# A change to a kernel

A Trainium2 kernel in raw Bass. Each change is traced through the code before it is run; then its result is given, and at the end why.

## The inputs

From the reference program:

~~~python
kernel_name = 'mk_prb_d2_jaxref_r8_b1ba3b'
~~~

The reference program's inputs, by name, type and shape:

~~~text
L0_attn_x: float32 [8, 512, 128]
L0_attn_Wq: float32 [128, 128]
L0_attn_bq: float32 [128]
L0_attn_Wk: float32 [128, 128]
L0_attn_bk: float32 [128]
L0_attn_Wv: float32 [128, 128]
L0_attn_bv: float32 [128]
L0_attn_Wo: float32 [128, 128]
L0_attn_bo: float32 [128]
L0_ffn_ln_w: float32 [128]
L0_ffn_Wg: float32 [128, 8]
L0_ffn_bg: float32 [8]
L0_ffn_W1a: float32 [8, 128, 512]
L0_ffn_b1a: float32 [8, 512]
L0_ffn_W1b: float32 [8, 128, 512]
L0_ffn_b1b: float32 [8, 512]
L0_ffn_W2: float32 [8, 512, 128]
L0_ffn_b2: float32 [8, 128]
L1_attn_Wq: float32 [128, 128]
L1_attn_bq: float32 [128]
L1_attn_Wdown: float32 [128, 32]
L1_attn_bdown: float32 [32]
L1_attn_Wup: float32 [32, 256]
L1_attn_bup: float32 [256]
L1_attn_Wout: float32 [128, 128]
L1_attn_bout: float32 [128]
L1_ffn_w_gate: float32 [352, 128]
L1_ffn_w_up: float32 [352, 128]
L1_ffn_w_down: float32 [128, 352]
~~~

## The kernel

This version passes the check below. Parts that the changes do not touch are left out, as marked.

~~~python
from contextlib import ExitStack, contextmanager
import concourse.bass as bass
from concourse import mybir
FP32, BF16, FP32R, I32 = mybir.dt.float32, mybir.dt.bfloat16, mybir.dt.float32r, mybir.dt.int32
ACT, ALU, AX = mybir.ActivationFunctionType, mybir.AluOpType, mybir.AxisListType
B, T, F, H, D = 8, 512, 128, 16, 8
P = 128
TT = T // P
NT = B * TT
TOK = B * T
E, FF = 8, 512
FT = FF // P
LAT = 32
I = 352
IT = [(0, 128), (128, 128), (256, 96)]
BLK = 16
# ... lines 17 to 24 left out
def pipelined(eng, n, unroll, head, tail, step):
# ... lines 26 to 31 left out
    if rounds:
        with eng.Fori(0, rounds) as r:
            for k in range(unroll):
                at = head + k
# ... lines 36 to 47 left out
def build(nc, a, out, upto=9):
# ... lines 49 to 57 left out
    with ctx:
# ... lines 59 to 85 left out
        ps = ctx.enter_context(nc.psum_tensor("ps", [P, 8, 512], FP32))
# ... lines 87 to 94 left out
        def prep(l, v_all, xn_tok, xf_hi=None, xf_lo=None):
            with stage() as (st, sem):
# ... lines 97 to 144 left out
                s_lat, s_latT, s_rot = s("latent_product"), s("latT_ready"), s("rotated_terms")
# ... lines 146 to 152 left out
                with nc.Block() as block:
# ... lines 154 to 175 left out
                    def _(act):
# ... lines 177 to 185 left out
                        def step(c, p, turn, edge):
                            late = edge is None or edge >= 2
# ... lines 188 to 443 left out
        def attention(l, v_all, wo_dram, bo_dram, scale):
            with stage() as (st, sem):
# ... lines 446 to 463 left out
                s_qk = [s(f"qk_loaded{p}") for p in range(2)]
# ... lines 465 to 468 left out
                s_sc, s_pr, s_av = s("scores_ready"), s("probs_ready"), s("values_applied")
                s_oa = s("output_evacuated")
                s_full, s_free = s("misc_bank_full"), s("misc_bank_free")
# ... lines 472 to 476 left out
                def misc(name, b, edge):
                    if edge == 0:
                        return 1 + FIRST_ORDER.index(name)
                    if edge == B:
                        return 6 + 8 * (B - 1) - 1 + ["TB", "OT", "WO"].index(name)
                    return (b - 1) * 8 + 6 + FULL_ORDER.index(name)
# ... lines 483 to 491 left out
                with nc.Block() as block:
                    @block.sync
                    def _(sp):
                        sp.dma_start(wo[:, :], wo_dram).then_inc(s_w, 16)
                        sp.dma_start(bo[:, :], bo_dram).then_inc(s_w, 16)
                        def load_qk(b, p):
                            for scr, halves in ((qscr[l], (QZ[:, p, 0], QZ[:, p, 1])), (kscr[l], (KS[:, p], KS[:, p]))):
                                src = scr[bass.ds(b, 1)].rearrange("b (pl hp g d) s t -> pl hp (b d s) g t", pl=2, hp=2, g=G)
                                for hp, dst in enumerate(halves):
                                    view = dst.rearrange("p (g pl) t -> p pl g t", pl=2)
                                    for pl in range(2):
                                        sp.dma_start(view[hp * KROWS:(hp + 1) * KROWS, pl], src[pl, hp]).then_inc(s_qk[p], 16)
                        def load_max(x, xp, g, p):
                            sp.wait_ge(s_m4, x + 1)
# ... lines 506 to 510 left out
                        sp.wait_ge(s_init, 2)
                        load_qk(0, 0)
                        load_max(0, 0, 0, 0)
                        def step(b, p, turn, edge):
                            for g in range(G):
# ... lines 516 to 518 left out
                                if g == 0 and edge != B - 1:
                                    if edge != 0:
                                        sp.wait_ge(s_sc, b * 64)
# ... lines 522 to 555 left out
                    def _(act):
                        def exps(b, p, edge, u):
                            if not (edge == 0 and u < 2):
                                act.wait_ge(s_av, b * 16 + (u - 1))
                            for j in range(J):
                                pos = 4 * u + j
                                act.wait_ge(s_sc, b * 64 + (pos + 1))
                                nc.scalar.activation(PR[:, u % 2, j, :], ps[:, pos % 3, :], ACT.Exp, scale=scale).then_inc(s_pr, 1)
                        def neg_max(x, xp, use, waits):
                            act.wait_ge(s_full, use + 1)
# ... lines 566 to 569 left out
                            act.sem_inc(s_free, 1)
                        def evacuate(b, half, edge):
                            act.wait_ge(s_av, b * 16 + 8 * (half + 1))
                            if edge != 0:
# ... lines 574 to 580 stand in the diff
                            nc.scalar.copy(oT[:, :], ps[:, MISC, :]).then_inc(s_oT, 1)
                            act.wait_ge(s_oT, b + 1)
                            act.sem_inc(s_free, 1)
                        neg_max(0, 0, 0, False)
                        def step(b, p, turn, edge):
                            for u in range(16):
                                exps(b, p, edge, u)
                                if u % 4 == 1 and not (edge == B - 1 and u == 13):
                                    g = u // 4
                                    neg_max(b * 4 + (g + 1), (g + 1) % 2, misc(f"m{u - 1}", b, edge),
# ... lines 591 to 593 left out
                                if u == 6 and edge != 0:
                                    out_T(b - 1, misc("OT", b, edge))
# ... lines 596 to 599 left out
                        out_T(B - 1, misc("OT", B, B))
                    @block.vector
                    def _(dve):
# ... lines 603 to 611 left out
                        def invert(b, half, use):
                            dve.wait_ge(s_full, use + 1)
                            nc.vector.reciprocal(rden[:, :, :], rows()[:, :, :, 8]).then_inc(s_rd, 1)
                        def normalise(b, half):
                            dve.wait_ge(s_rd, b * 2 + (half + 1))
                            dst = otok[:, :, :].rearrange("p i (j g d) -> p (i j) g d", g=G, d=D)[:, :, 2 * half:2 * half + 2, :]
                            nc.vector.tensor_tensor(dst, rows()[:, :, :, 0:8], rden[:, :, :].unsqueeze(3).to_broadcast([P, 16, 2, D]),
                                                    ALU.mult).then_inc(s_on, 1)
                        def release(b, half):
                            dve.wait_ge(s_on, b * 2 + (half + 1))
                            dve.sem_inc(s_free, 1)
                        def result(b, use):
                            dve.wait_ge(s_full, use + 1)
                            nc.vector.tensor_scalar(accT[:, span(b, T)], ps[:, MISC, :], bo[:, 0:1], None,
                                                    ALU.add).then_inc(s_free, 1)
# ... lines 627 to 634 left out
                        def step(b, p, turn, edge):
                            for u in range(16):
                                g = u // 4
                                if not (edge == B - 1 and g >= 2):
                                    if u % 4 == 0:
                                        dve.wait_ge(s_full, prev_m(b, edge, g) + 1)
                                for i in range(4):
                                    if not (edge == B - 1 and g >= 2):
                                        maxima(b, edge, g, u % 4, [i])
                                    if u == 8 and edge != 0 and i == 0:
                                        result(b - 1, misc("WO", b, edge))
                                    if u == 11 or u == 3 and edge != 0:
                                        of, half, use = (b, 0, "TA") if u == 11 else (b - 1, 1, "TB")
                                        if i == 0:
                                            invert(of, half, misc(use, b, edge))
# ... lines 650 to 654 left out
                        invert(B - 1, 1, misc("TB", B, B))
                        normalise(B - 1, 1)
                        release(B - 1, 1)
                        result(B - 1, misc("WO", B, B))
                    @block.tensor
                    def _(pe):
                        def heads(p, hp, slot, rows):
                            return QZ[0:rows, p, hp, slot, :], KS[0:rows, p, slot, :]
                        def max_products(b, p, turn, edge, g, u, which):
                            over, g2 = (g + 2) // 4, (g + 2) % 4
                            if g2 == 0 and u == 0 and 0 in which:
                                pe.wait_ge(s_qk[p ^ over], (turn(over) + 1) * QK_LOADS)
                            for i in which:
                                hp, pl, qt = i % 2, u // 2, 2 * (u % 2) + i // 2
                                k = 16 * (g + 2) + 4 * u + i
                                if not (edge == 0 and k < 2):
                                    pe.wait_ge(s_mxr, b * 64 + (k - 1))
                                q, kk = heads(p ^ over, hp, 2 * g2 + pl, 2 * KROWS)
                                nc.tensor.matmul(ps[:, SM + hp, :], q[:, qt * P:(qt + 1) * P], kk, start=True, stop=True
# ... lines 674 to 680 stand in the diff
                            if kt == 0 and 0 in which:
                                pe.wait_ge(s_mrow[g % 2], (b * 2 + (g // 2 + 1)) * M_LOADS)
                            for j in which:
                                pos = 4 * u + j
                                if pos >= 3:
                                    pe.wait_ge(s_pr, b * 64 + (pos - 2))
                                elif not first:
                                    pe.wait_ge(s_pr, (b - 1) * 64 + {0: 64, 1: 62, 2: 63}[pos])
# ... lines 689 to 691 left out
                        def apply_values(b, p, edge, u):
# ... lines 693 to 697 left out
                            pe.wait_ge(s_pr, b * 64 + 4 * (u + 1))
                            at = 9 if g % 2 == 0 else 0
                            for j in range(J):
                                last = nc.tensor.matmul(ps[32 * j:32 * j + 32, AVB + g // 2, :],
                                                        VA[:, p, kt * H + 4 * j + g, at:at + 32], PR[:, u % 2, j, :],
                                                        start=(g % 2 == 0 and kt == 0), stop=(g % 2 == 1 and kt == 3))
                            last.then_inc(s_av, 1)
                        def transpose_out(b, half, use):
                            pe.wait_ge(s_oa, b * 2 + (half + 1))
                            pe.wait_ge(s_free, use)
                            for i in range(TT):
                                last = nc.tensor.transpose(ps[:, MISC, i * P:(i + 1) * P], OA[:, half, i * P:(i + 1) * P], ident[:, :])
                            last.then_inc(s_full, 1)
                        def transpose_normalised(b, use):
                            pe.wait_ge(s_on, b * 2 + 2)
                            pe.wait_ge(s_free, use)
                            for i in range(TT):
                                last = nc.tensor.transpose(ps[:, MISC, i * P:(i + 1) * P], otok[:, i, :], ident[:, :])
                            last.then_inc(s_full, 1)
                        def project(b, use):
                            pe.wait_ge(s_oT, b + 1)
                            pe.wait_ge(s_free, use)
                            nc.tensor.matmul(ps[:, MISC, :], wo[:, :], oT[:, :], start=True, stop=True).then_inc(s_full, 1)
# ... lines 721 to 753 left out
        def experts(xf_hi, xf_lo):
            START = 8
            with stage() as (st, sem):
# ... lines 757 to 770 left out
                s_a, s_b, s_s, s_h = sem("a_product"), sem("b_product"), sem("silu_ready"), sem("hidden_ready")
                s_hi, s_lo, s_w2 = sem("hidden_high_ready"), sem("hidden_low_ready"), sem("w2_product")
                s_y, s_yt, s_ye = sem("y_evacuated"), sem("y_weighted"), sem("y_added")
# ... lines 774 to 783 left out
                with nc.Block() as block:
                    @block.sync
                    def _(sp):
                        def load(e, p):
                            for n, name in enumerate(("W1a", "W1b")):
                                sp.dma_start(raw[:, p, n, :], a[name][bass.ds(e, 1)].rearrange("e d f -> d (e f)")).then_inc(s_raw[p], 16)
                            sp.dma_start(raw[:, p, 2, :].rearrange("p (t d) -> p t d", d=F),
                                         a["W2"][bass.ds(e, 1)].rearrange("e (t p) d -> p (e t) d", p=P)).then_inc(s_raw[p], 16)
                            sp.dma_start(bias[:, p, :], a["b1"][bass.ds(e, 1)].rearrange("e p c -> p (e c)")).then_inc(s_raw[p], 16)
# ... lines 793 to 795 left out
                        def step(e, p, turn, edge):
                            if edge == E - 1:
                                return
                            sp.wait_ge(s_ye, e * B + START)
# ... lines 800 to 802 left out
                    def _(pool):
                        pool.sem_inc(s_yt, START)
# ... lines 805 to 860 left out
                    def _(dve):
# ... lines 862 to 865 left out
                        def hidden(u, ep, ft):
                            dve.wait_ge(s_s, u + 1 + START)
                            dve.wait_ge(s_b, u + 1 + START)
                            dve.wait_ge(s_lo, u - 1 + START)
                            nc.vector.scalar_tensor_tensor(h32[:, ft % 2, :], ps[:, B_BANK + ft % 2, :],
                                                           bias[:, ep, FT + ft:FT + ft + 1], act_a[:, ft % 2, :],
                                                           ALU.add, ALU.mult).then_inc(s_h, 1)
                        def prologue():
                            for x in (s_wlo, s_h, s_lo):
                                dve.sem_inc(x, START)
# ... lines 876 to 894 left out
                    def _(pe):
# ... lines 896 to 900 left out
                        def first_products(u, ep, c, ft):
                            pe.wait_ge(s_s, u - 1 + START)
                            at = slice(ft * P, ft * P + P)
# ... lines 904 to 906 left out
                            pe.wait_ge(s_h, u - 1 + START)
# ... lines 908 to 912 left out
                        def prologue():
                            for x in (s_a, s_b, s_w2):
                                pe.sem_inc(x, START)
# ... lines 916 to 918 left out
                        def unit(e, ep, turn, last, c, cp, ft, edge):
# ... lines 920 to 926 left out
                            if ft == 0:
                                pe.wait_ge(s_y, e * B + c - 1 + START)
# ... lines 929 to 931 left out
        def layer1():
            with stage() as (st, sem):
                def t(name, shape, dt=FP32):
                    return sb(f"{name}_1", shape, dt, st)
                IP = 3 * P
                NW = 9 * F // BLK
                NBX, NBH = F // BLK, I // BLK
                HH = H * H
                scale = 1.0 / D ** 0.5
# ... lines 941 to 965 left out
                gate = t("gate", [P, 2, I])
                h = t("h", [P, I])
                hs = t("hs", [P, 2, NBH])
                hsc = t("hsc", [P, 2, NBH])
                hw = t("hw", [P, 2, NBH, BLK])
                ht, hC = t("ht", [P, 2, NBH, BLK]), t("hC", [P, 2, NBH, BLK])
                hu = t("hu", [P, NBH, BLK])
                hq = t("hq", [P, 4, IP])
                hoT = t("hoT", [P, 2, 4, P])
# ... lines 975 to 977 left out
                prod = t("prod", [P, H * HH // 2])
                sc = t("sc", [P, 2, HH])
                pe_x = t("pe_x", [P, 4, HH])
                pv = t("pv", [P, 2, H * HH // 2])
                sh = t("sh", [P, 4, H])
                o = t("o", [P, F])
                on = t("on", [P, 4, F])
                oS = t("oS", [P, 2, TT, F])
# ... lines 986 to 991 left out
                s_xnS, s_xtr, s_xT = sem("xnS_ready"), sem("x_transposed"), sem("xT_ready")
                s_gu, s_sg, s_h = sem("gate_up_product"), sem("gate_silu"), sem("h_ready")
                s_hc, s_ht, s_hu, s_hq = sem("h_step"), sem("h_shifted"), sem("h_rounded"), sem("h_quantised")
                s_lat, s_latT, s_qkp, s_vp, s_v = sem("latent_product"), sem("latT_ready"), sem("qk_product"), sem("v_product"), sem("v_ready")
                s_rot, s_qk, s_pr, s_s, s_mx, s_sub = sem("rotary_terms"), sem("qk_ready"), sem("qk_multiplied"), sem("scores_ready"), sem("score_max"), sem("scores_shifted")
                s_e, s_pv, s_den, s_rd, s_o, s_on = sem("exp_ready"), sem("pv_multiplied"), sem("denominator"), sem("reciprocal"), sem("pv_summed"), sem("o_ready")
                s_htr, s_hoT, s_y, s_out1 = sem("ho_transposed"), sem("hoT_ready"), sem("y_product"), sem("out_ready")
# ... lines 999 to 1005 stand in the diff
                    return edge is None or edge - lag >= back
                def shifted(dve, wait, n0, src, absmax, scl, rec, v, e, shift, dst, nb, done, check=None):
                    k = [0]
                    def link(ins):
                        k[0] += 1
                        ins.then_inc(wait, 1)
                        dve.wait_ge(wait, n0 + k[0])
                    link(nc.vector.tensor_reduce(absmax, src, AX.X, ALU.max, apply_absolute_value=True))
                    if check:
                        check()
                    link(nc.vector.tensor_scalar(scl, absmax, 1.0 / 6.0, 1e-12, ALU.mult, ALU.max))
                    link(nc.vector.reciprocal(rec, scl))
                    link(nc.vector.scalar_tensor_tensor(v, src, HALF_ULP, rec.unsqueeze(2).to_broadcast([P, nb, BLK]), ALU.mult, ALU.mult))
                    link(nc.vector.tensor_scalar(e.bitcast(I32), v.bitcast(I32), 0x7F800000, None, ALU.bitwise_and))
                    link(nc.vector.tensor_scalar(shift, e, 1.0, 0.75 * 2 ** 23, ALU.max, ALU.mult))
                    nc.vector.tensor_tensor(dst, v, shift, ALU.add).then_inc(done, 1)
                with nc.Block() as block:
                    @block.sync
                    def _(sp):
                        sp.wait_ge(s_fr, 1)
                        flat = w[:, :, :].rearrange("p a b -> p (a b)")
                        for m, name in enumerate(("w_gate", "w_up")):
                            for k, (r0, rows) in enumerate(IT):
                                col = (3 * m + k) * F
                                sp.dma_start(flat[0:rows, col:col + F], a[name][r0:r0 + rows, :]).then_inc(s_w, 16)
                        sp.dma_start(flat[:, 6 * F:6 * F + I], a["w_down"]).then_inc(s_w, 16)
                        sp.wait_ge(s_fr, 2)
# ... lines 1033 to 1036 left out
                        for dst, src in loads:
                            sp.dma_start(dst, src).then_inc(s_aw, 16)
                        assert len(loads) == 10
                        def step(c, p, turn, edge):
                            sp.wait_ge(s_out1, (c + 1) * TT)
# ... lines 1042 to 1048 stand in the diff
                        nc.gpsimd.memset(hq[:, :, I:IP], 0.0).then_inc(s_hn, 1)
                        pool.wait_ge(s_hn, 2)
                        pool.wait_ge(s_var, 1)
                        nc.gpsimd.tensor_tensor(rstd, var, half_neg, ALU.pow).then_inc(s_rstd, 1)
                        def x_back(c, p, first=False):
# ... lines 1054 to 1058 left out
                            nc.gpsimd.tensor_tensor(xq[:, p, :, :].rearrange("p i (k c) -> p (i k) c", c=BLK), xu[:, :, :],
                                                    xsc[:, p, :].unsqueeze(2).to_broadcast([P, TT * NBX, BLK]), ALU.mult).then_inc(s_xq, 1)
                        def stage_xn(s, p, is_late):
                            if is_late:
                                pool.wait_ge(s_xtr, s - 1)
                            copy_by_one(xnS[:, p, :], xn_tok[:, bass.ds(s, 1), :].rearrange("p a f -> p (a f)")).then_inc(s_xnS, 1)
# ... lines 1065 to 1106 stand in the diff
                        nc.vector.memset(latT[LAT:LAT + 1, :, :], 1.0).then_inc(s_fr, 1)
                        nc.vector.memset(one[:, :], 1.0).then_inc(s_fr, 1)
                        me, m2e, mo, m2o = (stats[:, :, i] for i in (1, 2, 4, 5))
                        def moments(c, p, turn, edge):
# ... lines 1111 to 1119 left out
                        dve.wait_ge(s_st, NT)
                        row_variance(link, me, m2e, mo, m2o, mean, var, tmp_a, tmp_b, s_var)
                        dve.wait_ge(s_w, 16 * 7)
                        shifted(dve, s_wc, 0, w[:, :, :], wab[:, :], wsc[:, :], wrec[:, :], wv[:, :, :], wa[:, :, :], wt[:, :, :],
# ... lines 1124 to 1127 left out
                        nc.vector.tensor_tensor(wq[:, :, :], wv[:, :, :], wsc[:, :].unsqueeze(2).to_broadcast([P, NW, BLK]),
                                                ALU.mult).then_inc(s_wq, 1)
                        dve.wait_ge(s_rstd, 1)
                        def normalise(c, p, turn, edge):
                            if edge is None or edge >= 1:
                                dve.wait_ge(s_xn, c)
                            nc.vector.tensor_tensor(xc[:, :, :], x_tok[:, span(c, TT), :],
                                                    mean[:, span(c, TT)].unsqueeze(2).to_broadcast([P, TT, F]),
                                                    ALU.subtract).then_inc(s_xcd, 1)
                            dve.wait_ge(s_xcd, c + 1)
                            nc.vector.tensor_tensor(xn_tok[:, span(c, TT), :], xc[:, :, :],
                                                    rstd[:, span(c, TT)].unsqueeze(2).to_broadcast([P, TT, F]),
                                                    ALU.mult).then_inc(s_xn, 1)
                        pipelined(dve, B, 2, 2, 0, normalise)
                        dve.wait_ge(s_xn, B)
                        def x_quant(c, p, is_late, first=False):
                            def check():
                                if not first:
                                    dve.wait_ge(s_xt, c)
                                if is_late:
                                    dve.wait_ge(s_xq, c - 1)
                            shifted(dve, s_xc, c * LINKS, xn_tok[:, span(c, TT), :].rearrange("p i (k c) -> p (i k) c", c=BLK),
                                    xs[:, 0, :], xsc[:, p, :], xs[:, 1, :], xw[:, 0, :, :], xw[:, 1, :, :],
# ... lines 1151 to 1161 stand in the diff
                                                        table[:, q % 4, :].unsqueeze(1).to_broadcast([P, 2, F]), ALU.mult).then_inc(s_rot, 1)
# ... lines 1163 to 1183 stand in the diff
                        def head_output(r, q, edge):
                            p = q % 2
# ... lines 1186 to 1192 stand in the diff
                            nc.vector.tensor_reduce(o[:, :].rearrange("p (h d) -> p h d", d=D),
# ... lines 1194 to 1229 stand in the diff
                    def _(act):
                        def stage_acc(c, p, turn, edge):
                            if edge is None or edge >= 2:
                                act.wait_ge(s_acct, c - 1)
                            nc.scalar.copy(accS[:, p, :], accT[:, span(c, T)]).then_inc(s_accS, 1)
                        pipelined(act, B, 2, 2, 0, stage_acc)
                        for k in range(9):
                            act.wait_ge(s_wtr, k + 1)
                            nc.scalar.copy(WT[:, k, :], ps[:, 2 + k % 2, 0:P]).then_inc(s_wT, 1)
                        act.wait_ge(s_aw, 16 * 10)
                        act.wait_ge(s_fr, 4)
                        def step(s, q, turn, edge):
                            p = q % 2
                            if has(edge, 0):
                                act.wait_ge(s_xtr, s + 1)
                                if late(edge, 0, 2):
                                    act.wait_ge(s_qkp, s - 1)
                                    act.wait_ge(s_gu, s - 1)
                                nc.scalar.copy(xT[:, p, :, :], ps[:, XT, 0:2 * P].rearrange("p (a b) -> p a b", b=P)).then_inc(s_xT, 1)
                                act.wait_ge(s_lat, s + 1)
                                if late(edge, 0, 2):
# ... lines 1251 to 1253 left out
                                if late(edge, 0, 4):
                                    act.wait_ge(s_pv, s - 3)
                                nc.scalar.copy(v[:, q % 4, :], ps[:, XT, 3 * P:4 * P]).then_inc(s_v, 1)
                                act.wait_ge(s_gu, s + 1)
# ... lines 1258 to 1274 stand in the diff
                        def back(c, p, turn, edge):
                            pe.wait_ge(s_accS, c + 1)
                            if edge is None or edge >= 2:
                                pe.wait_ge(s_res, c - 1)
# ... lines 1279 to 1292 left out
                        def step(s, q, turn, edge):
                            p = q % 2
                            if has(edge, 0):
# ... lines 1296 to 1298 left out
                                if late(edge, 0, 1):
                                    pe.wait_ge(s_v, s)
                                nc.tensor.transpose(ps[:, XT, 0:P], xq[:, q // 4, q % 4, :], ident[:, :])
                                nc.tensor.transpose(ps[:, XT, P:2 * P], xnS[:, p, :], ident[:, :]).then_inc(s_xtr, 1)
                                pe.wait_ge(s_xT, s + 1)
                                nc.tensor.matmul(ps[0:LAT, XT, 2 * P:3 * P], wd[:, :], xT[:, p, 1, :], start=True, stop=True).then_inc(s_lat, 1)
                                if late(edge, 0, 1):
                                    pe.wait_ge(s_sg, s)
                                    pe.wait_ge(s_h, s)
                                nc.tensor.matmul(ps[:, GB, 0:I], xT[:, p, 0, :], WG, start=True, stop=True)
                                nc.tensor.matmul(ps[:, UB, 0:I], xT[:, p, 0, :], WU, start=True, stop=True).then_inc(s_gu, 1)
                                if late(edge, 0, 1):
                                    pe.wait_ge(s_rot, s * 2)
                                pe.wait_ge(s_latT, s + 1)
                                nc.tensor.matmul(ps[:, QK, :], latT[:, p, :], wkk[:, :, :].rearrange("p a f -> p (a f)"), start=True, stop=False)
# ... lines 1314 to 1329 stand in the diff
                                pe.wait_ge(s_hoT, r + 1)
                                for i in range(3):
                                    nc.tensor.matmul(y, hoT[:, at % 2, i, :], WT[:, 6 + i, :], start=False, stop=False)
                                nc.tensor.matmul(y, hoT[:, at % 2, 3, :], wo[:, :], start=False, stop=True).then_inc(s_y, 1)
                        pipelined(pe, STEPS, 8, HEAD, TAIL, step)
        with ExitStack() as xf_stack:
            xf_hi, xf_lo = (sb(n, [P, TOK], FP32R, xf_stack) for n in ("xf_hi", "xf_lo"))
            with ExitStack() as v_stack:
                v_all = sb("v_all0", [P, NT, F], FP32, v_stack)
                with ExitStack() as xn_stack:
                    prep(0, v_all, sb("xn_tok0", [P, NT, F], FP32, xn_stack), xf_hi, xf_lo)
# ... lines 1341 to 1350 left out
def _layout(inputs):
    import numpy as np
    w = {n: np.asarray(v) for n, v in inputs.items()}
    swap = np.arange(F).reshape(H, 2, D // 2)[:, ::-1].reshape(-1)
    up = w["L1_attn_Wup"].reshape(LAT, H, 2, D)
    bup = w["L1_attn_bup"].reshape(H, 2, D)
    upk, upv = up[:, :, 0].reshape(LAT, F), up[:, :, 1].reshape(LAT, F)
    bk, bv = bup[:, 0].reshape(F), bup[:, 1].reshape(F)
    inv_freq = (1.0 / np.float32(10000.0) ** (np.arange(0, D, 2, dtype=np.float32) / np.float32(D))).astype(np.float32)
    freqs = np.arange(T, dtype=np.float32)[:, None] * inv_freq[None, :]
    cos, sin = np.cos(freqs).astype(np.float32), np.sin(freqs).astype(np.float32)
    def by_tile(table):
        return np.tile(table, (1, H)).reshape(TT, P, F).transpose(1, 0, 2)
# ... lines 1364 to 1392 left out
~~~

## The check

Each version is built for the chip and then run in the instruction-level simulator with its race detector on. The run must end, and the outputs must be finite and agree with the reference within bounds. A version can fail by a data race, a semaphore race, a deadlock, NaN or inf, wrong values, a read of memory that it has not written, or a refusal by the build. The simulator fills memory that was never written with NaN and refuses most reads of bytes that still belong to an earlier tile.

## Change 1, to the kernel above

~~~diff
--- before.py
+++ after.py
@@ -574,7 +574,7 @@
                                 if half == 0:
                                     act.wait_ge(s_full, (misc("TA", b - 1, prev(edge)) if edge != 1 else misc("TA", 0, 0)) + 1)
                                 else:
-                                    act.wait_ge(s_full, misc("TB", b, edge) + 1)
+                                    act.wait_ge(s_full, misc("m12", b, edge) + 1)
                             nc.scalar.copy(OA[:, half, :], ps[:, AVB + half, :]).then_inc(s_oa, 1)
                         def out_T(b, use):
                             act.wait_ge(s_full, use + 1)
@@ -674,7 +674,8 @@
                                                  ).then_inc(s_mxp, 1)
                         def transpose_max(x_min1, g, use):
                             pe.wait_ge(s_mxr, (x_min1 + 2) * 16)
-                            pe.wait_ge(s_free, use)
+                            if g >= 0:
+                                pe.wait_ge(s_free, use)
                             nc.tensor.transpose(ps[0:16, MISC, 0:P], mx[:, (g + 1) % 2, :], ident[:, :]).then_inc(s_full, 1)
                         def scores(b, p, first, u, which):
                             g, kt = u // 4, u % 4
@@ -999,7 +1000,7 @@
                 s_out = [sem(f"out_written{p}") for p in range(2)]
                 XT, QK, GB, UB, HO, YB = 0, 1, 2, 3, 4, 5
                 LINKS = 6
-                STEPS, HEAD, TAIL = NT + 4, 8, 12
+                STEPS, HEAD, TAIL = NT + 5, 8, 13
                 def has(edge, lag):
                     return edge is None or 0 <= edge - lag < NT
                 def late(edge, lag, back):
@@ -1042,7 +1043,7 @@
                             sp.dma_start(out[bass.ds(c, 1)].rearrange("b (i p) f -> p (b i) f", p=P), oS[:, p, :, :]).then_inc(s_out[p], 16)
                         pipelined(sp, B, 2, 0, 0, step)
                         for p in range(2):
-                            sp.wait_ge(s_out[p], 16 * B // 2)
+                            sp.wait_ge(s_out[p], 16 * B // 2 + 16)
                     @block.gpsimd
                     def _(pool):
                         nc.gpsimd.memset(half_neg, -0.5).then_inc(s_hn, 1)
@@ -1065,42 +1066,45 @@
                         x_back(0, 0, True)
                         stage_xn(0, 0, False)
                         def step(s, q, turn, edge):
-                            p = q % 2
+                            p = 1 - q % 2
                             if q % 4 == 1 and has(edge, -TT):
                                 c = turn() * 2 + (q // 4 + 1)
-                                pool.wait_ge(s_xtr, (c - 1) * TT)
+                                if late(edge, 0, 4):
+                                    pool.wait_ge(s_xtr, (c - 1) * TT)
                                 x_back(c, (q // 4 + 1) % 2)
                             if has(edge, -1):
-                                stage_xn(s + 1, 1 - p, late(edge, -1, 2))
-                            if has(edge, 0):
-                                pool.wait_ge(s_rot, (s + 1) * 2)
-                                if late(edge, 0, 2):
-                                    pool.wait_ge(s_pr, s - 1)
+                                stage_xn(s + 1, 1 - q % 2, late(edge, -1, 2))
+                            if has(edge, 1):
+                                pool.wait_ge(s_rot, s * 2)
+                                if late(edge, 1, 2):
+                                    pool.wait_ge(s_pr, s - 2)
                                 nc.gpsimd.tensor_tensor(qk[:, p, :], rot[:, p, 0, :], rot[:, p, 1, :], ALU.add).then_inc(s_qk, 1)
-                            if has(edge, 2):
-                                r = s - 2
+                            if has(edge, 3):
+                                r = s - 3
                                 pool.wait_ge(s_e, r + 1)
                                 pool.wait_ge(s_v, r + 1)
-                                if late(edge, 2, 2):
+                                if late(edge, 3, 2):
                                     pool.wait_ge(s_o, r - 1)
                                 nc.gpsimd.tensor_tensor(pv[:, p, :].rearrange("p (h g d) -> p h g d", g=H, d=D),
-                                                        pe_x[:, (q - 2) % 4, :].rearrange("p (h g) -> p h g", g=H).unsqueeze(3).to_broadcast([P, H, H, D]),
-                                                        v[:, (q - 2) % 4, :].rearrange("p (g d) -> p g d", d=D).unsqueeze(1).to_broadcast([P, H, H, D]),
+                                                        pe_x[:, (q - 3) % 4, :].rearrange("p (h g) -> p h g", g=H).unsqueeze(3).to_broadcast([P, H, H, D]),
+                                                        v[:, (q - 3) % 4, :].rearrange("p (g d) -> p g d", d=D).unsqueeze(1).to_broadcast([P, H, H, D]),
                                                         ALU.mult).then_inc(s_pv, 1)
-                            if has(edge, 0):
-                                if late(edge, 0, 1):
-                                    pool.wait_ge(s_hq, s)
-                                pool.wait_ge(s_ht, s + 1)
+                            if has(edge, 1):
+                                if late(edge, 1, 1):
+                                    pool.wait_ge(s_hq, s - 1)
+                                pool.wait_ge(s_ht, s)
                                 nc.gpsimd.tensor_tensor(hu[:, :, :], ht[:, p, :, :], hC[:, p, :, :], ALU.subtract).then_inc(s_hu, 1)
-                                pool.wait_ge(s_hu, s + 1)
-                                if late(edge, 0, 4):
-                                    pool.wait_ge(s_htr, s - 3)
-                                nc.gpsimd.tensor_tensor(hq[:, q % 4, 0:I].rearrange("p (k c) -> p k c", c=BLK), hu[:, :, :],
+                                pool.wait_ge(s_hu, s)
+                                if late(edge, 1, 4):
+                                    pool.wait_ge(s_htr, s - 4)
+                                nc.gpsimd.tensor_tensor(hq[:, (q - 1) % 4, 0:I].rearrange("p (k c) -> p k c", c=BLK), hu[:, :, :],
                                                         hsc[:, p, :].unsqueeze(2).to_broadcast([P, NBH, BLK]), ALU.mult).then_inc(s_hq, 1)
                         pipelined(pool, STEPS, 8, HEAD, TAIL, step)
                     @block.vector
                     def _(dve):
                         link = Chain(dve, s_sm)
+                        for p in range(2):
+                            dve.sem_inc(s_out[p], 16)
                         nc.vector.memset(w[:, :, :], 0.0).then_inc(s_fr, 1)
                         dve.wait_ge(s_fr, 1)
                         nc.vector.memset(wkk[:, :, :], 0.0).then_inc(s_fr, 1)
@@ -1151,11 +1155,11 @@
                                     xC[:, p, :, :], xt[:, p, :, :], TT * NBX, s_xt, check)
                         x_quant(0, 0, False, True)
                         dve.wait_ge(s_aw, 16 * 10)
-                        def rotary(s, q, edge):
+                        def rotary(r, q, edge):
                             p = q % 2
-                            dve.wait_ge(s_qkp, s + 1)
-                            if late(edge, 0, 2):
-                                dve.wait_ge(s_qk, s - 1)
+                            dve.wait_ge(s_qkp, r + 1)
+                            if late(edge, 1, 2):
+                                dve.wait_ge(s_qk, r - 1)
                             terms = ps[:, QK, :].rearrange("p (a b f) -> p a b f", a=2, b=2)
                             for m, table in enumerate((cos, sin)):
                                 nc.vector.tensor_tensor(rot[:, p, m, :].rearrange("p (a f) -> p a f", a=2), terms[:, :, m, :],
@@ -1163,21 +1167,21 @@
                         def head_scores(r, q, edge):
                             p = q % 2
                             dve.wait_ge(s_qk, r + 1)
-                            if late(edge, 1, 1):
+                            if late(edge, 2, 1):
                                 dve.wait_ge(s_s, r)
                             nc.vector.tensor_tensor(prod[:, :].rearrange("p (h g d) -> p h g d", g=H, d=D),
                                                     qk[:, p, 0:F].rearrange("p (h d) -> p h d", d=D).unsqueeze(2).to_broadcast([P, H, H, D]),
                                                     qk[:, p, F:2 * F].rearrange("p (g d) -> p g d", d=D).unsqueeze(1).to_broadcast([P, H, H, D]),
                                                     ALU.mult).then_inc(s_pr, 1)
                             dve.wait_ge(s_pr, r + 1)
-                            if late(edge, 1, 1):
+                            if late(edge, 2, 1):
                                 dve.wait_ge(s_sub, r)
                             nc.vector.tensor_reduce(sc[:, 0, :], prod[:, :].rearrange("p (a d) -> p a d", d=D), AX.X, ALU.add).then_inc(s_s, 1)
                             dve.wait_ge(s_s, r + 1)
                             rows = sc[:, 0, :].rearrange("p (h g) -> p h g", g=H)
                             nc.vector.tensor_reduce(sh[:, 0, :], rows, AX.X, ALU.max).then_inc(s_mx, 1)
                             dve.wait_ge(s_mx, r + 1)
-                            if late(edge, 1, 1):
+                            if late(edge, 2, 1):
                                 dve.wait_ge(s_e, r)
                             nc.vector.tensor_tensor(sc[:, 1, :].rearrange("p (h g) -> p h g", g=H), rows,
                                                     sh[:, 0, :].unsqueeze(2).to_broadcast([P, H, H]), ALU.subtract).then_inc(s_sub, 1)
@@ -1186,7 +1190,7 @@
                             dve.wait_ge(s_e, r + 1)
                             nc.vector.tensor_reduce(sh[:, 1, :], pe_x[:, q % 4, :].rearrange("p (h g) -> p h g", g=H), AX.X, ALU.add).then_inc(s_den, 1)
                             dve.wait_ge(s_den, r + 1)
-                            if late(edge, 2, 1):
+                            if late(edge, 3, 1):
                                 dve.wait_ge(s_on, r)
                             nc.vector.reciprocal(sh[:, 2, :], sh[:, 1, :]).then_inc(s_rd, 1)
                             dve.wait_ge(s_pv, r + 1)
@@ -1194,36 +1198,38 @@
                                                     pv[:, p, :].rearrange("p (h g d) -> p h d g", g=H, d=D), AX.X, ALU.add).then_inc(s_o, 1)
                             dve.wait_ge(s_o, r + 1)
                             dve.wait_ge(s_rd, r + 1)
-                            if late(edge, 2, 4):
+                            if late(edge, 3, 4):
                                 dve.wait_ge(s_htr, r - 3)
                             nc.vector.tensor_tensor(on[:, q % 4, :].rearrange("p (h d) -> p h d", d=D), o[:, :].rearrange("p (h d) -> p h d", d=D),
                                                     sh[:, 2, :].unsqueeze(2).to_broadcast([P, H, D]), ALU.mult).then_inc(s_on, 1)
+                        def hidden(r, q, edge):
+                            p = q % 2
+                            dve.wait_ge(s_sg, r + 1)
+                            if late(edge, 1, 1):
+                                dve.wait_ge(s_ht, r)
+                            nc.vector.tensor_tensor(h[:, :], gate[:, p, :], ps[:, UB, 0:I], ALU.mult).then_inc(s_h, 1)
+                            dve.wait_ge(s_h, r + 1)
+                            def check():
+                                if late(edge, 1, 2):
+                                    dve.wait_ge(s_hq, r - 1)
+                            shifted(dve, s_hc, r * LINKS, h[:, :].rearrange("p (k c) -> p k c", c=BLK), hs[:, 0, :], hsc[:, p, :],
+                                    hs[:, 1, :], hw[:, 0, :, :], hw[:, 1, :, :], hC[:, p, :, :], ht[:, p, :, :], NBH, s_ht, check)
                         def step(s, q, turn, edge):
-                            p = q % 2
-                            if has(edge, 0):
-                                rotary(s, q, edge)
-                                dve.wait_ge(s_sg, s + 1)
-                                if late(edge, 0, 1):
-                                    dve.wait_ge(s_ht, s)
-                                nc.vector.tensor_tensor(h[:, :], gate[:, p, :], ps[:, UB, 0:I], ALU.mult).then_inc(s_h, 1)
-                                dve.wait_ge(s_h, s + 1)
-                                def check():
-                                    if late(edge, 0, 2):
-                                        dve.wait_ge(s_hq, s - 1)
-                                shifted(dve, s_hc, s * LINKS, h[:, :].rearrange("p (k c) -> p k c", c=BLK), hs[:, 0, :], hsc[:, p, :],
-                                        hs[:, 1, :], hw[:, 0, :, :], hw[:, 1, :, :], hC[:, p, :, :], ht[:, p, :, :], NBH, s_ht, check)
+                            if has(edge, 1):
+                                rotary(s - 1, (q - 1) % 8, edge)
+                                hidden(s - 1, (q - 1) % 8, edge)
                             if q % 4 == 1 and has(edge, -TT):
                                 x_quant(turn() * 2 + (q // 4 + 1), (q // 4 + 1) % 2, late(edge, 0, 4))
-                            if has(edge, 1):
-                                head_scores(s - 1, (q - 1) % 8, edge)
                             if has(edge, 2):
-                                head_output(s - 2, (q - 2) % 8, edge)
-                            if has(edge, 4):
-                                r, at = s - 4, (q - 4) % 8
+                                head_scores(s - 2, (q - 2) % 8, edge)
+                            if has(edge, 3):
+                                head_output(s - 3, (q - 3) % 8, edge)
+                            if has(edge, 5):
+                                r, at = s - 5, (q - 5) % 8
                                 dve.wait_ge(s_y, r + 1)
-                                if at % 4 == 0 and late(edge, 4, 8):
-                                    dve.wait_ge(s_out[at // 4], turn(-4) * 16)
-                                nc.vector.tensor_tensor(oS[:, at // 4, at % 4, :], ps[:, YB + p, 0:F],
+                                if at % 4 == 0 and late(edge, 5, 8):
+                                    dve.wait_ge(s_out[at // 4], turn(-5) * 16 + 16)
+                                nc.vector.tensor_tensor(oS[:, at // 4, at % 4, :], ps[:, YB + at % 2, 0:F],
                                                         x_tok[:, bass.ds(r, 1), :].rearrange("p a f -> p (a f)"), ALU.add).then_inc(s_out1, 1)
                         pipelined(dve, STEPS, 8, HEAD, TAIL, step)
                     @block.scalar
@@ -1258,17 +1264,17 @@
                                 if late(edge, 0, 2):
                                     act.wait_ge(s_h, s - 1)
                                 nc.scalar.activation(gate[:, p, :], ps[:, GB, 0:I], ACT.Silu).then_inc(s_sg, 1)
-                            if has(edge, 3):
-                                act.wait_ge(s_htr, s - 2)
-                                if late(edge, 3, 2):
-                                    act.wait_ge(s_y, s - 4)
-                                nc.scalar.copy(hoT[:, (q - 3) % 2, :, :], ps[:, HO, :].rearrange("p (a b) -> p a b", b=P)).then_inc(s_hoT, 1)
-                            if has(edge, 1):
-                                act.wait_ge(s_sub, s)
-                                if late(edge, 1, 4):
-                                    act.wait_ge(s_pv, s - 4)
-                                    act.wait_ge(s_den, s - 4)
-                                nc.scalar.activation(pe_x[:, (q - 1) % 4, :], sc[:, 1, :], ACT.Exp, scale=scale).then_inc(s_e, 1)
+                            if has(edge, 4):
+                                act.wait_ge(s_htr, s - 3)
+                                if late(edge, 4, 2):
+                                    act.wait_ge(s_y, s - 5)
+                                nc.scalar.copy(hoT[:, p, :, :], ps[:, HO, :].rearrange("p (a b) -> p a b", b=P)).then_inc(s_hoT, 1)
+                            if has(edge, 2):
+                                act.wait_ge(s_sub, s - 1)
+                                if late(edge, 2, 4):
+                                    act.wait_ge(s_pv, s - 5)
+                                    act.wait_ge(s_den, s - 5)
+                                nc.scalar.activation(pe_x[:, (q - 2) % 4, :], sc[:, 1, :], ACT.Exp, scale=scale).then_inc(s_e, 1)
                         pipelined(act, STEPS, 8, HEAD, TAIL, step)
                     @block.tensor
                     def _(pe):
@@ -1314,16 +1320,16 @@
                                 nc.tensor.matmul(ps[:, QK, 0:2 * F], xT[:, p, 1, :], wqq[:, :, :].rearrange("p a f -> p (a f)"),
                                                  start=False, stop=True).then_inc(s_qkp, 1)
                                 nc.tensor.matmul(ps[:, XT, 3 * P:4 * P], latT[:, p, :], wvv[:, :], start=True, stop=True).then_inc(s_vp, 1)
-                            if has(edge, 3):
-                                r, at = s - 3, (q - 3) % 8
+                            if has(edge, 4):
+                                r, at = s - 4, (q - 4) % 8
                                 pe.wait_ge(s_hq, r + 1)
                                 pe.wait_ge(s_on, r + 1)
-                                if late(edge, 3, 1):
+                                if late(edge, 4, 1):
                                     pe.wait_ge(s_hoT, r)
                                 for i in range(3):
                                     nc.tensor.transpose(ps[:, HO, i * P:(i + 1) * P], hq[:, at % 4, i * P:(i + 1) * P], ident[:, :])
                                 nc.tensor.transpose(ps[:, HO, 3 * P:4 * P], on[:, at % 4, :], ident[:, :]).then_inc(s_htr, 1)
-                                if late(edge, 3, 2):
+                                if late(edge, 4, 2):
                                     pe.wait_ge(s_out1, r - 1)
                                 y = ps[:, YB + at % 2, 0:F]
                                 nc.tensor.matmul(y, one[:, :], bo[:, :], start=True, stop=False)
~~~

### Trace

1. The hunks in order.
- `evacuate` (ScalarE, attention): for `half == 1`, the wait on `s_full` moves from use `misc("TB", b, edge)` to use `misc("m12", b, edge)`. It guards `OA[:, 1]`.
- `transpose_max` (TensorE): the `s_free` wait is skipped when `g < 0`. Bank `MISC`.
- `layer1` constants: `STEPS, HEAD, TAIL` become NT+5, 8, 13.
- Sync tail: the `s_out[p]` wait rises by 16.
- GpSimd step: rotary sum, `pv` and `hq` work lag one step more; `p` becomes `1 - q % 2`; `x_back` waits on `s_xtr` only when late.
- VectorE: 16 is added to each `s_out[p]`; `rotary` and `hidden` lag 1, scores 2, output 3, residual add 5.
- ScalarE: `hoT` copy lag 4, `Exp` lag 2.
- TensorE: the transposes and y products move to lag 4.

2. First hunk: the numbering of uses. `misc` gives use 0 to the prologue (`neg_max(0, 0, 0, False)`), 1 to 5 to batch 0, and (b-1)*8+6+index to batch b with eight names per batch. For edge B the base is `6 + 8 * (B - 1) - 1`. With B=8 that is 61.
Without the -1, seven full batches would end at use 61, so the tail would begin at 62. The -1 says that one use is absent. Which one? ScalarE skips `neg_max` under `not (edge == B - 1 and u == 13)`, and u=13 names `m12`. VectorE agrees: `not (edge == B - 1 and g >= 2)` removes its last maxima. So batch 7 has no `m12` use.

3. `FULL_ORDER` is left out, so can the index of `m12` be fixed? In batch 7 the formula has no correction for `edge == B - 1`. Any name placed after `m12` would there be numbered one above its real use, and TensorE's `pe.wait_ge(s_free, use)` would ask for one release more than had been made, stalling the passing code. So `m12` is last, index 7. The printed times agree: the `TA` result is consumed at u=11 and `m12` at u=13.
The names are m0, m4, m8, m12, TA, TB, OT and WO, which makes eight.

4. Middle trip, b=3, edge None: `m12` is 2*8+6+7=29, so `evacuate(3, 1, None)` waits `s_full >= 30`. Uses up to 29 include batch 3's TB, which transposes batch 2's half 1 out of `OA`, so the overwrite hazard is covered. TensorE makes use 29 from row maxima and a `MISC` release, neither of which needs this evacuation; ScalarE itself consumes it in `neg_max` at u=13. This trip closes.

5. First trips: for b=0 and half 1, `m12` is 5 and the wait is 6, met by batch 0's own use 5. For b=1, `m12` is 13 and the wait is 14, met by batch 1's own use 13.

6. Last trip, b=7, edge 7. `misc("m12", 7, 7)` = 6*8+6+7 = 61, so ScalarE waits `s_full >= 62`. The real uses through batch 7 are 0 to 60, leaving `s_full` at 61. Who makes the 62nd? Use 61 is `misc("TB", B, B)` = 61+0, which VectorE reads in `invert(B - 1, 1, misc("TB", B, B))`. TensorE makes it in `transpose_out(7, 1, 61)`, which opens with `pe.wait_ge(s_oa, b * 2 + (half + 1))`, that is `s_oa >= 16`.
`s_oa` is incremented once per `evacuate`: 2 per batch, and the sixteenth is `evacuate(7, 1, ...)` itself, whose `.then_inc(s_oa, 1)` stands behind the `s_full >= 62` wait. The two instructions wait on each other.

7. Could the hidden call pass another edge for batch 7? Neither 7 nor None changes the formula's result. Passing B would look up `m12` in `["TB", "OT", "WO"]`, which raises an error, and the old TB wait with edge B would have deadlocked on its own use. So the passing code uses the ordinary formula. Could anything else raise `s_full`? The later producers, `transpose_normalised(7)` and `project(7)`, need `s_on >= 16` and `s_oT >= 8`, both downstream of TB. Nothing opens the cycle.

8. Second hunk. The only call with g = -1 is the prologue's, whose row index g+1 is 0 and whose use is 0; `s_free >= 0` is always true. If other calls have g from 0, they keep the wait. The call lines are left out, but the ScalarE counterpart `neg_max(0, 0, 0, False)` matches use 0. It closes.

9. `layer1` counts: NT=32, STEPS=37, minus 8 and 13 leaves 16, two rounds of eight. Lag 5 ends at s=36, the last step. Parity: GpSimd `p` = (q-1)%2 serves `rot`, `qk` and `ht` at lag 1, and (q-3)%2 is the same for `pv`. `hoT[:, p]` equals (q-4)%2, matching TensorE's `at % 2`.

10. Output guard: at s=9, r=4, `at`=4, `turn(-5)` is 0 in value and the wait is 16, met by VectorE's own early increment. At s=13, r=8, `at`=0, the wait is 32: the increment plus one output DMA. Sync's final 16*4+16=80 matches four DMAs and the 16.

11. Hazards from the lag: TensorE overwrites `QK` after `s_rot >= s * 2` and `UB` after `s_h >= s`, both produced by VectorE in its step s for r=s-1, which needs only products of s-1. `x_back` at s=1 writes `xq` half 1 for the first time, so no earlier reader exists. These close.

12. Weighing. The pipeline shift in `layer1` appears consistent. The attention hunk names a use that batch 7 does not have, and its number falls on the transpose that depends on the waiting evacuation. This is certain on every schedule and comes in attention's last batch. The forecast is a deadlock, with ScalarE at `s_full >= 62` and TensorE at `s_oa >= 16`.

Verdict before the run: it deadlocks (chance of passing: 5 in 100).

### Result

The version deadlocked.

~~~text
DeadlockException: Deadlock detected!
simulate(): machine quiescent with 9 timeline(s) still parked — deadlock:
  Core 0: ACT waits for PE, PE waits for ACT.
  The program has branches, so an instruction said to be still to come may never run.
  Core 0: ACT is stuck at I-2699 (TensorCopy, kernel.py:578): misc_bank_full_a0 (Sem170) is 61 and must be >= 62. PE I-5654 (Matmult, kernel.py:710) would add 1, but comes 4 instructions after I-5650, where PE is stuck; 2 more instructions would add to it.
  Core 0: PE is stuck at I-5650 (EventSemaphore, just before kernel.py:710): output_evacuated_a0 (Sem169) is 15 and must be >= 16. ACT I-2699 (TensorCopy, kernel.py:578) would add 1, but ACT is stuck at it.
  Core 0: SP is stuck at I-5676 (EventSemaphore, just after kernel.py:509): barrier_Pool_Activation_PE_DVE_SP_release (Sem97) is 0 and must be >= 1. PL I-5679 (EventSemaphore, just before kernel.py:78) would add 4, but comes 1 instruction after I-5678, where PL is stuck; 5 more instructions would add to it.
  Core 0: DVE is stuck at I-3649 (Reciprocal, kernel.py:614): misc_bank_full_a0 (Sem170) is 61 and must be >= 62. PE I-5654 (Matmult, kernel.py:710) would add 1, but comes 4 instructions after I-5650, where PE is stuck; 2 more instructions would
~~~

## Trying a fix

Step 6 of the trace found this fault. Sem170 is `s_full`: ScalarE's evacuation copy needs 62, while 61 uses were made. Sem169 is `s_oa`: TensorE needs 16, has 15, and the missing increment belongs to that same copy. The changed `misc("m12", b, edge)` line can again name `TB`.

~~~diff
--- before.py
+++ after.py
@@ -575,5 +575,5 @@
                                     act.wait_ge(s_full, (misc("TA", b - 1, prev(edge)) if edge != 1 else misc("TA", 0, 0)) + 1)
                                 else:
-                                    act.wait_ge(s_full, misc("m12", b, edge) + 1)
+                                    act.wait_ge(s_full, misc("TB", b, edge) + 1)
                             nc.scalar.copy(OA[:, half, :], ps[:, AVB + half, :]).then_inc(s_oa, 1)
                         def out_T(b, use):
~~~

`TB` of batch 7 transposes batch 6's half 1, so its use needs only 14 evacuations and comes before the sixteenth. It is also the last reader of `OA[:, 1]` before the overwrite, so the guard stays complete. The risk is a fault in `layer1` that the deadlock hid: the longer lags, the ring slots, or the 16 that VectorE adds to `s_out`. The printed counts and slots agree on all three, which makes a pass likely. Chance of passing: 88 in 100.

The patched version passed the check.

The run confirms that with the wait on `TB` the deadlock is gone, and that the `layer1` shift and the added 16 on `s_out` pass together in the simulator; no run tested any of them alone, and the version was not run on a chip. The patch cures the fault. It gives up the first hunk, whose only changed line returns to its old form; the other hunks stay.

## Why change 1 failed

The rule comes from the code and the message: a wait for a count of uses of a shared bank can be met only if the use that brings the count is made and does not depend on the waiter. Before the change, the wait named a use that reads the previous batch's half 1, so it rested only on evacuations already made. A chip would hang too (not run): the waits are unsatisfiable, a cause of hangs that the Trainium skill's page on debugging hangs lists.

The trace in hindsight. The forecast was right, by the real cause. Step 6 decided it, and its numbers hold against the message. Step 3's index 7 for `m12` rested on the left-out `FULL_ORDER`; the 62 in the message agrees with it. Step 8 leaned on call lines not printed. The patched version keeps the other hunks and passes, which agrees with steps 8 to 11 in the simulator only; it settles nothing about the chip.

To carry over. When a wait is moved to another numbered use of a shared bank, check that the use exists in the last trip; if it is skipped there, its number falls on the next use, which may depend on the waiter.
